# A change to a kernel

A Trainium2 kernel in raw Bass. Each change is traced through the code before it is run; then its result is given, and at the end why.

## The inputs

From the reference program:

~~~python
kernel_name = 'mk_sandwich_d1_jaxref_r8_afa092'
_drawn_inputs = setup_inputs
def setup_inputs(seed: int=0):
    np.random.seed(seed)
    _w = jnp.asarray
    def _L0_attn_setup():
        import jax, jax.numpy as jnp
        import numpy as np
        B, S, E, H = (4, 512, 128, 16)
        D = E // H
        def _phi(x):
            return jax.nn.elu(x) + 1.0
        key = jax.random.key(seed)
        k1, k2, k3 = jax.random.split(key, 3)
        x = jax.random.normal(k1, (B, S, E), dtype=jnp.float32)
        W_qkv = jax.random.normal(k2, (E, 3 * E), dtype=jnp.float32) * E ** (-0.5)
        b_qkv = jnp.zeros((3 * E,), dtype=jnp.float32)
        W_proj = jax.random.normal(k3, (E, E), dtype=jnp.float32) * E ** (-0.5)
        b_proj = jnp.zeros((E,), dtype=jnp.float32)
        return {'x': x, 'W_qkv': W_qkv, 'b_qkv': b_qkv, 'W_proj': W_proj, 'b_proj': b_proj}
    _L0_attn_in = _L0_attn_setup()
    def _L0_ffn_setup():
        import jax, jax.numpy as jnp
        import numpy as np
        EPS = 1e-05
        LN_EPS = 1e-05
        NUM_EXPERTS = 8
        TOP_K = 2
        HIDDEN = 128
        INTER = 256
        def _swiglu(x, wg, wu, wd):
            return jax.nn.silu(x @ wg) * (x @ wu) @ wd
        key = jax.random.key(seed)
        ks = jax.random.split(key, 10)
        B, S, H, I, E = (8, 512, HIDDEN, INTER, NUM_EXPERTS)
        std_h = 1.0 / np.sqrt(H)
        std_i = 1.0 / np.sqrt(I)
        return {'x': jax.random.normal(ks[0], (B, S, H), dtype=jnp.float32), 'ln_scale': jnp.ones((H,), dtype=jnp.float32), 'ln_bias': jnp.zeros((H,), dtype=jnp.float32), 'gate_w': jax.random.normal(ks[1], (E, H), dtype=jnp.float32) * 0.01, 'Wg': jax.random.normal(ks[2], (E, H, I), dtype=jnp.float32) * std_h, 'Wu': jax.random.normal(ks[3], (E, H, I), dtype=jnp.float32) * std_h, 'Wd': jax.random.normal(ks[4], (E, I, H), dtype=jnp.float32) * std_i, 'sWg': jax.random.normal(ks[5], (H, I), dtype=jnp.float32) * std_h, 'sWu': jax.random.normal(ks[6], (H, I), dtype=jnp.float32) * std_h, 'sWd': jax.random.normal(ks[7], (I, H), dtype=jnp.float32) * std_i}
    _L0_ffn_in = _L0_ffn_setup()
    _d = {'L0_attn_x': _L0_attn_in['x'], 'L0_attn_W_qkv': _L0_attn_in['W_qkv'], 'L0_attn_b_qkv': _L0_attn_in['b_qkv'], 'L0_attn_W_proj': _L0_attn_in['W_proj'], 'L0_attn_b_proj': _L0_attn_in['b_proj'], 'L0_ffn_ln_scale': _L0_ffn_in['ln_scale'], 'L0_ffn_ln_bias': _L0_ffn_in['ln_bias'], 'L0_ffn_gate_w': _L0_ffn_in['gate_w'], 'L0_ffn_Wg': _L0_ffn_in['Wg'], 'L0_ffn_Wu': _L0_ffn_in['Wu'], 'L0_ffn_Wd': _L0_ffn_in['Wd'], 'L0_ffn_sWg': _L0_ffn_in['sWg'], 'L0_ffn_sWu': _L0_ffn_in['sWu'], 'L0_ffn_sWd': _L0_ffn_in['sWd']}
    _x0 = _d['L0_attn_x']
    _d['L0_attn_x'] = jax.random.normal(jax.random.fold_in(jax.random.key(seed), 1), (8, 1024, 128), dtype=_x0.dtype)
    del _x0
    return _d
def setup_inputs(seed=0):
    import zlib
    import numpy as np
    out = dict(_drawn_inputs(seed))
    spreads = {'L0_attn_b_qkv': (0.0, 0.1),
     'L0_attn_b_proj': (0.0, 0.1),
     'L0_ffn_ln_scale': (1.0, 0.2),
     'L0_ffn_ln_bias': (0.0, 0.1)}
    factors = {}
    for name, (base, spread) in spreads.items():
        noise = np.random.default_rng([zlib.crc32(name.encode()), seed]).standard_normal(out[name].shape)
        drawn = base * np.exp(spread * noise) if base else spread * noise
        out[name] = jnp.asarray(drawn.astype(out[name].dtype))
    for name, factor in factors.items():
        out[name] = (out[name] * factor).astype(out[name].dtype)
    return out
~~~

## The kernel

This version passes the check below. Parts that the changes do not touch are left out, as marked.

~~~python
import concourse.bass as bass
from concourse import mybir
from contextlib import ExitStack
import math
P = 128
E = 128
B, S = 8, 1024
NT = S // P
HEADS, D = 16, 8
INTER = 256
IC = INTER // P
NE = 8
TOK = B * S
W = 2 * P
# ... lines 15 to 19 left out
TILES = 2
WSLOTS = 4
XDEEP = 4
# ... lines 23 to 27 left out
QU = 8
GROUPS = UNITS // QU
HALF = QU // 2
HALVES = UNITS // HALF
YB = 4
FIRST = 5
WINDOW = 2
N1 = 32
N2 = UNITS - N1
J1 = N1 // QU
# ... lines 38 to 50 left out
ROUTER_AT = tuple(range(43, 59))
PRODUCTS_AT = (40, 47, 58, 66)
# ... lines 53 to 56 left out
LATE = 2
STRAND = 6
SPLIT_STEP = 41
SEVENTH = B - 2
RANKS_OF = {5: SEVENTH, 21: B - 1}
T_AT = (14, 16)
LOGITS_AT = 18
COUNT_AT = 24
X_AHEAD = 3
SLOTS7_FROM = 5
MAIN_FROM = 5
ROUTER_FROM = 18
WEIGHTS_FROM = 21
SLOTS_FROM = 22
TABLE_FROM = 24
U_AFTER = 12
UT_AFTER = (14, 16)
EXP_AFTER = {4: SEVENTH, 20: B - 1}
# ... lines 75 to 81 stand in the diff
C_NORM_FROM = {0: 62, 1: 67}
C_NORM_STEP = 2
PACK_AT = 5
XNT_AT = 6
Q_AT = 6
XN_TILES = {1: range(0, 4), 2: range(4, 6), 4: range(6, 8)}
EXP_AT = 5
KEEP = 2 * NT * E + NT
def program(nc, x, w_qkv, b_qkv, w_proj, b_proj, ln_scale, ln_bias, gate_w, wg, wu, wd, swg, swu, swd, out):
    f32, f32r, bf16, i32 = mybir.dt.float32, mybir.dt.float32r, mybir.dt.bfloat16, mybir.dt.int32
    ALU, ACT, AX = mybir.AluOpType, mybir.ActivationFunctionType, mybir.AxisListType
    ds = bass.ds
    x_v = x.rearrange("b (p t) f -> b p (t f)", t=NT)
    out_v = out.rearrange("b (p t) f -> b p (t f)", t=NT)
    wgu_dram = nc.dram_tensor("wgu_dram", (NE, P, 2 * INTER), f32, kind="Internal").ap()
    slots_dram = nc.dram_tensor("slots_dram", (SLOTS, ROW), f32, kind="Internal").ap()
    routed_dram = nc.dram_tensor("routed_dram", (2 * TOK + PADS, E), f32, kind="Internal").ap()
    routed_v = routed_dram[0:2 * TOK, :].rearrange("(b p t) f -> b p (t f)", b=B, p=P)
    ctx = ExitStack()
    with ctx:
# ... lines 102 to 105 left out
        def sem(name):
            return ctx.enter_context(nc.semaphore(name))
# ... lines 108 to 112 left out
        ident = sb("ident", [P, P])
        ones = sb("ones", [P, P])
        ones_bf = sb("ones_bf", [P, 512], bf16)
# ... lines 116 to 136 left out
        pad_rows = sb("pad_rows", [P, TILES * NE, ROW])
# ... lines 138 to 142 left out
        spare_rows = keep[:, 4:6, :].rearrange("p b n -> p (b n)")[:, 0:TILES * NE * ROW].rearrange("p (e n) -> p e n", n=ROW)
# ... lines 144 to 174 left out
        total_bf = sb("total_bf", [P, NE], bf16)
# ... lines 176 to 188 left out
        xb = [xn, v1]
# ... lines 190 to 195 left out
        cnt = sb("cnt", [P, NE])
# ... lines 197 to 204 left out
        through = sb("through", [P, 1 + NE])
# ... lines 206 to 230 left out
        st_c = sb("st_c", [P, 2 * NT, 6])
        r_c = sb("r_c", [P, 2, 2 * NT])
        bank_t = [pb("bank_t0"), pb("bank_t1")]
        bank_p = [pb("bank_p0"), pb("bank_p1")]
        bank_g = [pb("bank_g0"), pb("bank_g1")]
        bank_h = [pb("bank_h0"), pb("bank_h1")]
        ring = [bank_g[0], bank_h[0], bank_g[1], bank_h[1]]
        w_loaded, sw_loaded, ew_loaded = sem("w_loaded"), sem("sw_loaded"), sem("ew_loaded")
        x_loaded = [sem("x_loaded0"), sem("x_loaded1")]
        consts = sem("consts")
        spares = sem("spares")
        w_out = sem("w_out")
        w_in = [sem(f"w_in{i}") for i in range(WSLOTS)]
        spare_in = sem("spare_in")
        setup = sem("setup")
        setup_ps = sem("setup_ps")
        zero_rows, bias_set, xn_dve = sem("zero_rows"), sem("bias_set"), sem("xn_dve")
# ... lines 248 to 254 stand in the diff
        ssilu, sy_sb = sem("ssilu"), sem("sy_sb")
        silu, y_sb = sem("silu"), sem("y_sb")
        y_normed = sem("y_normed")
        norm_done = sem("norm_done")
        u_dve, u_act, xn_act = sem("u_dve"), sem("u_act"), sem("xn_act")
        logit_read, rank_read = sem("logit_read"), sem("rank_read")
        dve = sem("dve")
        sp_passed = sem("sp_passed")
        dve_passed, pool_passed = sem("dve_passed"), sem("pool_passed")
        att_sb, pq_sb, pk_sb, kvm_sb = sem("att_sb"), sem("pq_sb"), sem("pk_sb"), sem("kvm_sb")
        x1_done = sem("x1_done")
        r_ready, oh_ready, slots_ready, rc_ready = sem("r_ready"), sem("oh_ready"), sem("slots_ready"), sem("rc_ready")
        hid_sb, yi_sb = sem("hid_sb"), sem("yi_sb")
        shid_sb = sem("shid_sb")
        pads_ready, table_ready = sem("pads_ready"), sem("table_ready")
        res_ready = sem("res_ready")
        lane_out = [sem("lane_out0"), sem("lane_out1"), sem("lane_out2"), sem("lane_out3")]
        pads_in = sem("pads_in")
        xb_in = [sem(f"xb_in{i}") for i in range(QU)]
        y_out = [[sem(f"y_out{i}_{t}") for t in range(TILES)] for i in range(YB)]
        stored = sem("stored")
# ... lines 276 to 282 stand in the diff
            return isinstance(b, int)
        def w_unit(i):
            return wgu[0][:, i % WSLOTS, :]
        def pair(b):
            places = [wgu[1][:, i * NE // 2:(i + 1) * NE // 2, :].rearrange("p e n -> p (e n)") for i in range(2)]
            places += [pad_rows[:, :, :].rearrange("p e n -> p (e n)")[:, 0:2 * NT * E], u_rows_[:, :, :, :].rearrange("p a t n -> p (a t n)")[:, 0:2 * NT * E]]
            return places[b % SLOTS_C].rearrange("p (t c n) -> p t c n", c=2, n=E)
        def late(b):
            return is_int(b) and b >= B - LATE
        def uT_at(b):
            return xnT if is_int(b) and b == B - 1 else uT
        def kept(b, a, z):
            return keep[:, ds(b, 1), a:z].rearrange("p b n -> p (b n)")
        def schedule(step):
            for s in range(B):
                step(s, s % 2)
# ... lines 299 to 305 stand in the diff
            return not is_int(b) or 0 <= b < B
        block = ctx.enter_context(nc.Block())
        @block.sync
        def _(sp):
            def load_x(b):
                if b >= 2:
                    sp.wait_ge(x_loaded[b % 2], 16 * (b // 2))
                sp.dma_start(kept(b, 0, NT * E), x_v[b, :, :]).then_inc(x_loaded[b % 2], 16)
            load_x(0)
            sp.dma_start(wqkv[:, :], w_qkv).then_inc(w_loaded, 16)
            for i in range(3):
                sp.dma_start(bias3[i:i + 1, :], b_qkv.rearrange("(a n) -> a n", a=1)).then_inc(w_loaded, 16)
            sp.dma_start(gate_t[:, :], gate_w.rearrange("e f -> f e"), allow_slow_non_contiguous=True).then_inc(w_loaded, 16)
            sp.dma_start(ln_sc[:, :], ln_scale.rearrange("(f a) -> f a", a=1)).then_inc(w_loaded, 16)
            sp.dma_start(ln_bi[:, :], ln_bias.rearrange("(f a) -> f a", a=1)).then_inc(w_loaded, 16)
            load_x(1)
            sp.dma_start(swgu[:, 0:INTER], swg).then_inc(sw_loaded, 16)
            sp.dma_start(swgu[:, INTER:2 * INTER], swu).then_inc(sw_loaded, 16)
# ... lines 324 to 350 left out
            def load_unit(n):
                i = n % QU
                row = sp.value_load(unit_row[0:1, n:n + 1], min_val=0, max_val=SLOTS - W)
                sp.dma_start(xb[i // HALF][:, TILES * (i % HALF):TILES * (i % HALF) + TILES, :],
                             slots_dram[ds(row, W), :].rearrange("(p t) n -> p t n", t=TILES)).then_inc(xb_in[i], 16)
            def load_pads():
                sp.wait_ge(pads_ready, 1)
                for e in range(NE):
                    row = sp.value_load(pad_i[0:1, e:e + 1], min_val=0, max_val=NE * CAP - W)
                    sp.dma_start(slots_dram[ds(row, W), :].rearrange("(p t) n -> p (t n)", t=TILES),
                                 pad_rows[:, TILES * e:TILES * e + TILES, :].rearrange("p t n -> p (t n)")).then_inc(pads_in, 16)
# ... lines 362 to 372 left out
            for lane in lane_out:
                sp.wait_ge(lane, 16 * (2 * NT // LANES) * FIRST)
# ... lines 375 to 380 left out
            for n in range(UNITS - WSLOTS):
                sp.wait_ge(up_ps, n + 1)
                if n + WSLOTS == N1:
# ... lines 384 to 389 left out
                if n + QU < N1 or N1 <= n < UNITS - QU:
                    load_unit(n + QU)
                if n == N1 - 1:
# ... lines 393 to 395 left out
                    for i in range(QU):
                        load_unit(N1 + i)
# ... lines 398 to 406 left out
            for b in range(FIRST, B - 1):
# ... lines 408 to 416 left out
        def _(pool):
# ... lines 418 to 422 left out
            link(g.memset(ident[:, :], 0.0))
            link(g.memset(ones[:, :], 1.0))
            link(g.memset(ones_bf[:, :], 1.0))
# ... lines 426 to 436 left out
            link(g.memset(total_bf[:, :], 0.0))
# ... lines 438 to 449 left out
            link(g.affine_select(out=ident[:, :], in_=ident[:, :], compare_op=ALU.not_equal, fill=1.0, base=0, pattern=[[-1, P]], channel_multiplier=1))
# ... lines 451 to 457 left out
            link(g.iota(spare_rows[:, :, E:E + 1], [[2, TILES * NE], [0, 1]], base=2 * TOK + 2 * NE * W, channel_multiplier=2 * TILES * NE, allow_small_or_imprecise_dtypes=True))
            link(g.iota(pad_rows[:, :, E:E + 1], [[2 * P, TILES * NE], [0, 1]], base=2 * TOK, channel_multiplier=2, allow_small_or_imprecise_dtypes=True))
# ... lines 460 to 462 left out
            def scatter(k, par):
                pool.wait_ge(slots_ready, k + 1)
                for i in range(2 * NT):
                    t, c = divmod(i, 2)
                    at = k * 2 * NT + i
                    if (i % LANES if k < FIRST else i) == 0 and at:
                        for lane in lane_out:
                            pool.wait_ge(lane, 16 * (at // LANES))
                    if k >= FIRST and i >= WINDOW:
# ... lines 472 to 474 left out
            def scatter_y(n):
# ... lines 476 to 478 left out
                for t in range(TILES):
                    pool.wait_ge(y_sb, TILES * n + t + 1)
                    at = TILES * k + t
# ... lines 482 to 493 left out
        def _(pe):
            mm = nc.tensor.matmul
            pe.wait_ge(consts, 1)
            def gate_sums():
                pe.wait_ge(setup_ps, 1)
                mm(bank_h[0][:, 0:NE], ones[:, :], gate_s[:, :], start=True, stop=True)
                mm(bank_h[0][:, NE:2 * NE], ln_bi_w[:, :], gate_t[:, :], start=True, stop=True).then_inc(setup_ps, 1)
            def attn(k, uses):
                pe.wait_ge(kvm_sb, of(k, 1, 1))
                pe.wait_ge(pq_sb, of(k, 2, 2))
                for i in uses:
# ... lines 505 to 508 left out
                    for h in range(2):
                        t = 2 * i + h
                        mm(bank_p[i % 2][:, 256 * h:256 * h + E + HEADS], pqT[:, t * P:(t + 1) * P], kvm[:, :], start=h == 0, stop=False)
                    sums = bank_p[i % 2][:, :].rearrange("p (h n) -> p h n", h=2)[:, :, E:E + HEADS]
                    mm(sums, ones_bf[:, 0:P], eps_z[:, :, :], start=False, stop=True).then_inc(attn_ps, 1)
            def transpose_xn(f):
                pe.wait_ge(xn_act, of(f, 1, 1))
                for i in range(2):
                    if f == 0 and i == 1:
                        pe.wait_ge(xn_dve, 1)
                    if has(f - 2):
# ... lines 520 to 523 left out
                    elif has(f - 1):
# ... lines 525 to 528 left out
                    for t in range(4 * i, 4 * i + 4):
                        last = nc.tensor.transpose(bank_t[i][:, (t % 4) * P:(t % 4 + 1) * P], xn[:, t, 0:E], ident[:, :])
                    last.then_inc(xnT_ps, 1)
            def queries(f):
                for i in range(2):
# ... lines 534 to 536 left out
                    if f == 0:
                        mm(bank_p[i][:, :], wqkv[:, 0:E], xnT[:, i * 512:(i + 1) * 512], start=True, stop=False)
                        pe.wait_ge(bias_set, 1)
                        mm(bank_p[i][:, :], bias_bf[:, 0:E], ones_bf[:, :], start=False, stop=True).then_inc(q_ps, 1)
                    else:
                        mm(bank_p[i][:, :], bias_bf[:, 0:E], ones_bf[:, :], start=True, stop=False)
                        mm(bank_p[i][:, :], wqkv[:, 0:E], xnT[:, i * 512:(i + 1) * 512], start=False, stop=True).then_inc(q_ps, 1)
            def keys_values(f):
                for i in range(4):
# ... lines 546 to 549 left out
                    for h in range(2):
                        t = 2 * i + h
                        o = bank_p[i % 2][:, 256 * h:256 * h + 256]
                        mm(o, ones_bf[:, 0:P], bias_bf[:, E:3 * E], start=True, stop=False)
                        last = mm(o, xnT[:, t * P:(t + 1) * P], wqkv[:, E:3 * E], start=False, stop=True)
                    last.then_inc(kv_ps, 1)
                for t in range(NT):
                    if t % 2 == 0:
                        pe.wait_ge(pk_sb, of(f, 4, t // 2 + 1))
                    last = mm(bank_t[0][:, 0:E + 1], pk[:, t, :], v1[:, t, 0:E + 1], start=t == 0, stop=t == NT - 1)
                last.then_inc(sum_ps, 1)
            def shared(m, par, stage, tiles=range(4)):
# ... lines 562 to 565 left out
                def gate_up(c, which):
                    bank = ring[(k + 2 * c + which) % 4]
                    last = mm(bank[:, :], swgu[:, which * INTER + c * P:which * INTER + (c + 1) * P], uT_at(m)[:, half * 512:(half + 1) * 512], start=True, stop=True)
                    last.then_inc(sup_ps if which else sgate_ps, 1)
# ... lines 570 to 580 left out
                if stage in (2, 5):
                    gate_up(1, 0)
                    if not first:
                        pe.wait_ge(sy_sb, of(m, 2, half))
                    gate_up(1, 1)
                if stage in (4, 6):
                    pe.wait_ge(shid_sb, of(m, 4, 2 * half + 2))
                    for t in tiles:
                        for c in range(IC):
                            last = mm(ring[k % 4][:, t * P:(t + 1) * P], hid_s[:, half, c, t * P:(t + 1) * P], swdn[:, c * E:(c + 1) * E], start=c == 0, stop=c == IC - 1)
                    if t == 3:
                        last.then_inc(sy_ps, 1)
            def transpose_u(k, par, uses):
                for i in uses:
                    pe.wait_ge(u_act if i else u_dve, of(k, 1, 1))
                    if i == 1 and has(k + 1):
                        pe.wait_ge(kvm_sb, of(k, 1, 2))
                    if i == 1 and k == B - 1:
                        pe.wait_ge(uT_sb, 2 * k + 1)
                    for t in range(4 * i, 4 * i + 4):
                        last = nc.tensor.transpose(u_bank(k, i)[:, (t % 4) * P:(t % 4 + 1) * P], u_row[par][:, t, 0:E], ident[:, :])
                    last.then_inc(uT_ps, 1)
            def logits(k):
                for t in range(NT):
                    if t % 4 == 0:
                        pe.wait_ge(uT_sb, of(k, 2, t // 4 + 1))
                    last = mm(bank_t[1][:, t * NE:(t + 1) * NE], uT_at(k)[:, t * P:(t + 1) * P], gate_c[:, :], start=True, stop=True)
                last.then_inc(logit_ps, 1)
# ... lines 609 to 615 stand in the diff
                for s in range(1, NT):
                    mm(o[:, 64 + s * NE:128], ones_bf[:, 0:P], oh[:, 0:(NT - s) * NE], start=False, stop=False)
                mm(o[:, 64:128], ones_bf[:, 0:P], total_bf[:, :].unsqueeze(1).to_broadcast([P, NT, NE]), start=False, stop=True).then_inc(rank_ps, 1)
            def step(s, par):
                m = s - 1
                if has(s):
                    keys_values(s)
                if has(m):
                    transpose_u(m, 1 - par, range(1))
                if has(s):
                    attn(s, range(2))
                own = has(m) and not late(m)
                for stage in range(STAGES):
                    if has(s + 1) and stage == XNT_AT:
                        transpose_xn(s + 1)
                    if own:
                        shared(m, 1 - par, stage, range(2) if stage == STAGES - 1 else range(4))
                    if stage < 2 and has(s):
# ... lines 634 to 640 stand in the diff
                        queries(s + 1)
                    if own and stage == STAGES - 1:
                        shared(m, 1 - par, stage, range(2, 4))
# ... lines 644 to 649 stand in the diff
                    transpose_u(m, m % 2, [T_AT.index(n)])
                if n == LOGITS_AT:
                    pe.wait_ge(uT_sb, 2 * B)
                    logits(m)
                if n in RANKS_OF:
                    ranks(RANKS_OF[n])
                if n == COUNT_AT:
                    pe.wait_ge(oh_ready, B + 1)
                    mm(bank_t[1][:, 128:128 + NE], ones_bf[:, 0:P], total_bf[:, :], start=True, stop=True).then_inc(cnt_ps, 1)
            for _ in range(WARM):
                mm(bank_h[1][:, 0:P], ident[:, :], ident[:, :], start=True, stop=True)
            transpose_xn(0)
            pe.wait_ge(w_loaded, 16 * 7)
            queries(0)
            gate_sums()
            pe.wait_ge(sw_loaded, 16 * 3)
            schedule(step)
# ... lines 667 to 674 left out
            def transpose_x(x_bank_, i, j):
                k = i % QU
                pe.wait_ge(xb_in[k], (j + i // QU) * 16 + 16)
                for t in range(TILES):
                    last = nc.tensor.transpose(x_bank_[:, t * P:(t + 1) * P], xb[k // HALF][:, TILES * (k % HALF) + t, 0:E], ident[:, :])
                last.then_inc(xbT_ps, 1)
            def gate_up(j, n_, i, first):
                pe.wait_ge(w_in[i % WSLOTS], j * (16 * QU // WSLOTS) + 16 * (i // WSLOTS) + 16)
                for bank, which, done, read in ((bank_g, 0, gate_ps, silu), (bank_p, 1, up_ps, hid_sb)):
                    if not first or i >= 2:
                        pe.wait_ge(read, n_ - 1)
                    for c in range(IC):
                        last = mm(bank[i % 2][:, c * W:(c + 1) * W], w_unit(i)[:, which * INTER + c * P:which * INTER + (c + 1) * P], xbT[:, i % XDEEP, :], start=True, stop=True)
                    last.then_inc(done, 1)
            def down(n_, i, e, first):
                if not first:
                    pe.wait_ge(y_sb, TILES * n_ - TILES)
                bank = bank_h[i % 2]
                for t in range(TILES):
                    for c in range(IC):
                        last = mm(bank[:, t * E:(t + 1) * E], hid[:, i % XDEEP, c * W + t * P:c * W + (t + 1) * P],
                                  wdn[:, ds(e, 1), c * E:(c + 1) * E].rearrange("p e n -> p (e n)"), start=c == 0, stop=c == IC - 1)
                last.then_inc(y_ps, 1)
            def group(j, one, first, final):
                e = group_experts()
                for i in range(QU):
                    n_ = j * QU + i
                    if one:
                        last_batch(n_)
                    if not (final and i >= QU - X_AHEAD):
                        pe.wait_ge(xbT_sb, n_ + 3 if one else n_ + 2)
                        transpose_x(bank_t[0 if one else (i + X_AHEAD) % 2], i + X_AHEAD, j)
                    pe.wait_ge(xbT_sb, n_ + 1)
                    gate_up(j, n_, i, first)
                    if i == PACK_AT and not final:
                        load_pack(j + 1)
                    if not first or i >= 2:
                        down(n_ - 2, (i - 2) % QU, e[i - 2], first and one and i < 4)
                return e
            def drain(j, e):
                for i in (QU - 2, QU - 1):
                    n_ = j * QU + i
# ... lines 717 to 729 stand in the diff
                    drain(j, e)
                    pe.wait_ge(silu, MID)
                    pe.wait_ge(y_sb, TILES * MID)
                    late_stages(B - 2)
                    pe.wait_ge(sy_sb, 2 * (B - 1))
            drain(J1 - 1, e)
            pe.wait_ge(silu, N1)
            pe.wait_ge(y_sb, TILES * N1)
            late_stages(B - 1)
            pe.wait_ge(table_ready, 2)
            load_pack(J1)
            for n in range(X_AHEAD):
                if n >= 2:
                    pe.wait_ge(xbT_sb, N1 + n - 1)
                transpose_x(bank_t[n % 2], n, J1)
            pe.wait_ge(sy_sb, 2 * B)
            group(J1, False, True, False)
# ... lines 747 to 751 left out
        def _(act):
            A = nc.scalar.activation
            def xnT_of(f):
                for i in range(2):
                    act.wait_ge(xnT_ps, of(f, 2, i + 1))
                    A(xnT[:, i * 512:(i + 1) * 512], bank_t[i][:, :], ACT.Copy).then_inc(xnT_sb, 1)
# ... lines 758 to 767 left out
            def silu_of(n):
                act.wait_ge(gate_ps, n + 1)
                A(act_g[n % XDEEP], bank_g[n % 2][:, :], ACT.Silu).then_inc(silu, 1)
# ... lines 771 to 789 left out
            def step(s, par):
                if has(s):
                    exps_q(s)
                if has(s - 2) and not late(s - 2):
                    shared(s - 2, par, STAGES - 1)
                if has(s):
                    exps_kv(s)
                k = s - 1
                if has(k):
                    u_of(k, 1 - par)
                    uT_of(k, 0)
                own = has(k) and not late(k)
                for stage in range(STAGES):
                    if has(s + 1) and stage == XNT_AT:
# ... lines 804 to 806 left out
                    if has(k) and stage == 1:
                        uT_of(k, 1)
                    if has(s + 1) and stage in XN_TILES:
# ... lines 810 to 812 left out
            def shared(m, par, stage):
# ... lines 814 to 821 left out
                if stage in (4, 6):
                    act.wait_ge(sy_ps, of(m, 2, half + 1))
                    A(kept(m, (NT + 4 * half) * E, (NT + 4 * half + 4) * E), ring[k % 4][:, :], ACT.Copy).then_inc(sy_sb, 1)
# ... lines 825 to 838 left out
            n_zero = TILES * NE * ROW
# ... lines 840 to 844 left out
            def x_of(n):
                act.wait_ge(xbT_ps, n + 1)
                A(xbT[:, n % XDEEP, :], x_bank(n)[:, 0:W], ACT.Copy).then_inc(xbT_sb, 1)
            def y_of(n):
# ... lines 849 to 856 left out
                for t in range(TILES):
                    at = TILES * k + t
# ... lines 859 to 870 left out
            def units(a, z):
                for n in range(a, a + X_AHEAD):
                    x_of(n)
                for n in range(a, z):
# ... lines 875 to 880 left out
                    if n + X_AHEAD < z:
                        x_of(n + X_AHEAD)
# ... lines 883 to 886 left out
                    for g in early_norm:
                        if n >= C_NORM_FROM[g]:
                            for _ in range(C_NORM_STEP):
                                next(early_norm[g], None)
# ... lines 891 to 893 left out
            act.wait_ge(shid_sb, 4 * (B - LATE))
            act.wait_ge(pq_sb, 2 * B)
            units(0, N1)
            act.wait_ge(hid_sb, N1)
            late_stages(B - 1)
            act.wait_ge(shid_sb, 4 * B)
            units(N1, UNITS)
# ... lines 901 to 904 left out
        def _(dv):
            v = nc.vector
            base, n = [0], [0]
            def inc(ins):
                n[0] += 1
                ins.then_inc(dve, 1)
                return n[0]
            def wait(k=None):
                dv.wait_ge(dve, base[0] + (n[0] if k is None else k))
# ... lines 914 to 970 left out
            def weights_setup():
# ... lines 972 to 977 left out
                for i in range(3):
# ... lines 979 to 982 left out
                    c = inc(v.scalar_tensor_tensor(out=bias_acc[0:3, :], in0=bias_part[0:3, :], scalar=ident[0:3, i:i + 1], in1=bias_acc[0:3, :], op0=ALU.mult, op1=ALU.add))
# ... lines 984 to 990 left out
                v.tensor_copy(gate_b[:, :], bank_h[0][:, NE:2 * NE])
                v.scalar_tensor_tensor(out=gate_c[:, :], in0=bank_h[0][:, 0:NE], scalar=-1.0 / E, in1=gate_s[:, :], op0=ALU.mult, op1=ALU.add).then_inc(setup_ps, 1)
                yield
            def phi(f):
# ... lines 995 to 1006 left out
                v.tensor_tensor(kvm[:, 0:E].rearrange("p (h m) -> p h m", m=D), bank_t[0][:, 0:E].rearrange("p (h m) -> p h m", m=D),
                                head_mask[:, :].unsqueeze(2).to_broadcast([P, HEADS, D]), ALU.mult)
                v.tensor_scalar(kvm[:, E:E + HEADS], head_mask[:, :], bank_t[0][:, E:E + 1], None, ALU.mult).then_inc(kvm_sb, 1)
# ... lines 1010 to 1014 left out
            def products(m, par):
                for half in range(2):
                    for c in range(2):
                        count = of(m, 4, 2 * half + c + 1)
                        dv.wait_ge(ssilu, count)
                        dv.wait_ge(sup_ps, count)
                        if not (is_int(m) and m == 0):
                            dv.wait_ge(sy_ps, of(m, 2, half - 1))
                        v.tensor_tensor(hid_s[:, half, c, :], act_s[:, c, :], ring[(par * 2 + half + 2 * c + 1) % 4][:, :], ALU.mult).then_inc(shid_sb, 1)
                        yield
            def attention(f):
                for i in range(4):
# ... lines 1027 to 1031 left out
                    for h in range(2):
                        last = v.tensor_tensor(att[:, 2 * i + h, :].rearrange("p (h m) -> p h m", m=D), a[:, h, 0:E].rearrange("p (h m) -> p h m", m=D),
                                               zr[:, i % 2, h, :].unsqueeze(2).to_broadcast([P, HEADS, D]), ALU.mult)
                    last.then_inc(att_sb, 1)
                    yield
                dv.wait_ge(att_sb, of(f, 4, 4))
            def residual(k, par):
                x1 = kept(k, 0, NT * E).rearrange("p (t n) -> p t n", n=E)
                for t in range(NT):
                    last = v.scalar_tensor_tensor(out=x1[:, t, :], in0=att[:, t, :], scalar=r_a[:, t:t + 1], in1=kept(k, t * E, (t + 1) * E), op0=ALU.mult, op1=ALU.add)
                    if t < NT - 1:
                        yield
                last.then_inc(x1_done, 1)
# ... lines 1045 to 1073 left out
            def u_rows(k, par):
# ... lines 1075 to 1080 left out
                for t in range(NT // 2):
                    last = v.tensor_scalar(u_row[par][:, t, 0:E], kept(k, t * E, (t + 1) * E), r_r[par][:, NT + t:NT + t + 1], nb_r[par][:, t:t + 1], ALU.mult, ALU.add)
                    if t < NT // 2 - 1:
                        yield
                last.then_inc(u_dve, 1)
# ... lines 1086 to 1095 left out
            def router(m, par):
                dv.wait_ge(logit_ps, of(m, 1, 1))
                c = inc(v.tensor_tensor(lg[:, :, :], bank_t[1][:, 0:NT * NE].rearrange("p (t e) -> p t e", e=NE), bc(r_4[:, :]), ALU.mult))
# ... lines 1099 to 1143 left out
                yield
            def weights(m, par):
                dv.wait_ge(r_done, of(m, 1, 1))
                c = inc(v.tensor_reduce(esum[:, :], r_exp[:, :, 0:NE], AX.X, ALU.add))
                yield
                wait(c)
                c = inc(v.scalar_tensor_tensor(out=den[:, :], in0=esum[:, :], scalar=EPS, in1=r_exp[:, :, NE], op0=ALU.mult, op1=ALU.add))
                yield
                wait(c)
                c = inc(v.tensor_scalar(den[:, :], den[:, :], 1.0, None, ALU.add))
                yield
                wait(c)
                c = inc(v.reciprocal(u_row[par][:, :, E + 2], den[:, :]))
                yield
                wait(c)
                v.scalar_tensor_tensor(out=u_row[par][:, :, E + 3], in0=r_exp[:, :, NE], scalar=-1.0, in1=u_row[par][:, :, E + 2], op0=ALU.add, op1=ALU.mult).then_inc(slots_ready, 1)
                yield
# ... lines 1161 to 1168 stand in the diff
                c = inc(v.tensor_tensor(total[:, :], total[:, :], total_new[:, :], ALU.add))
                yield
                wait(c)
                inc(v.tensor_copy(total_bf[:, :], total[:, :]))
                inc(v.tensor_tensor(oh1[:, :, :], oh1[:, :, :], pos[:, :, :], ALU.mult))
                c = inc(v.tensor_tensor(oh2[:, :, :], oh2[:, :, :], pos[:, :, :], ALU.mult))
                yield
                wait(c)
                inc(v.tensor_reduce(slot_f[:, 0:NT], oh1[:, :, :], AX.X, ALU.add))
                c = inc(v.tensor_reduce(slot_f[:, NT:2 * NT], oh2[:, :, :], AX.X, ALU.add))
                yield
                wait(c)
                inc(v.tensor_copy(slot_i[par][:, :], slot_f[:, :]))
                yield
            def main(s, par):
                if has(s - 1):
                    yield from residual(s - 1, 1 - par)
                    yield from norms(s - 1, s + 1 if has(s + 1) else None, 1 - par)
                    yield from u_rows(s - 1, 1 - par)
                if has(s):
# ... lines 1189 to 1195 left out
            def nothing():
                return iter(())
            def numbers(a, z):
# ... lines 1199 to 1205 left out
                inc(v.tensor_scalar(unit_ei[:, at], unit_w[:, at], float(NE - 1), None, ALU.min))
                c = inc(v.tensor_scalar(unit_e[:, u], unit_w[:, at], float(NE - 1), None, ALU.min))
                yield
                wait(c)
                n_g = (z - a) // QU
                c = inc(v.tensor_tensor(own_terms[:, groups, :], unit_e[:, u].rearrange("p (g u) -> p g u", u=QU), powers[:, :].unsqueeze(1).to_broadcast([P, n_g, QU]), ALU.mult))
                yield
                wait(c)
                inc(v.tensor_reduce(own_f[:, groups], own_terms[:, groups, :], AX.X, ALU.add))
                before = unit_e[:, at].rearrange("p (g u) -> p g u", u=QU)
                c = inc(v.scalar_tensor_tensor(out=before_i[:, groups], in0=before[:, :, 1], scalar=float(NE), in1=before[:, :, 0], op0=ALU.mult, op1=ALU.add))
                yield
                wait(c)
                inc(v.tensor_copy(own_i[:, groups], own_f[:, groups]))
                c = inc(v.tensor_scalar(before_i[:, groups], before_i[:, groups], 3 * QU, None, ALU.logical_shift_left))
                yield
                wait(c)
# ... lines 1223 to 1229 stand in the diff
                wait(c)
                c = inc(v.tensor_scalar(tl_s[:, :], tl_i[:, :], 8, None, ALU.arith_shift_right))
                yield
                wait(c)
                c = inc(v.tensor_copy(tl[:, :], tl_s[:, :]))
                yield
                wait(c)
                inc(v.tensor_scalar(gain[:, :], tl[:, 0:NE], float(-W), float(CAP + (1 << SHIFT)), ALU.mult, ALU.add))
                c = inc(v.tensor_tensor(tl8[:, :, :], lower8[:, :, :], tl[:, 0:NE].unsqueeze(1).to_broadcast([P, NE, NE]), ALU.mult))
                yield
                wait(c)
                c = inc(v.tensor_reduce(cum[:, :], tl8[:, :, :], AX.X, ALU.add))
                yield
                wait(c)
                p1 = past[:, 0:N1 * NE].rearrange("p (u e) -> p u e", e=NE)
                c1 = inc(v.tensor_scalar(through[:, 1:1 + NE], cum[:, :], float(N1), None, ALU.min))
                c = inc(v.tensor_tensor(p1, unit_no[:, 0:N1].unsqueeze(2).to_broadcast([P, N1, NE]),
                                     cum[:, :].unsqueeze(1).to_broadcast([P, N1, NE]), ALU.is_ge))
                yield
                wait(c1)
                c1 = inc(v.tensor_tensor(length[:, NE:2 * NE], through[:, 1:1 + NE], through[:, 0:NE], ALU.subtract))
                wait(c)
                c = inc(v.tensor_tensor(p1, p1, gain[:, :].unsqueeze(1).to_broadcast([P, N1, NE]), ALU.mult))
                yield
                wait(c1)
                inc(v.scalar_tensor_tensor(out=starts[:, 0:NE], in0=length[:, NE:2 * NE], scalar=float(W), in1=expert_key[:, :], op0=ALU.mult, op1=ALU.add))
                inc(v.scalar_tensor_tensor(out=starts[:, NE:2 * NE], in0=tl[:, NE:2 * NE], scalar=float(W), in1=expert_key[:, :], op0=ALU.mult, op1=ALU.add))
                inc(v.tensor_tensor(length[:, 0:NE], tl[:, NE:2 * NE], length[:, NE:2 * NE], ALU.subtract))
                wait(c)
                c = inc(v.tensor_reduce(pk_sum[:, 0:N1], p1, AX.X, ALU.add))
                yield
                wait(c)
                c = inc(v.scalar_tensor_tensor(out=pk_i[:, 0:N1], in0=unit_no[:, 0:N1], scalar=float(W), in1=pk_sum[:, 0:N1], op0=ALU.mult, op1=ALU.add))
                yield
                wait(c)
                yield from numbers(0, N1)
            def table2():
                dv.wait_ge(cnt_ps, 1)
                c = inc(v.tensor_copy(cnt[:, :], bank_t[1][:, 128:128 + NE]))
                yield
                wait(c)
                inc(v.tensor_tensor(pad_f[:, :], cnt[:, :], region[:, :], ALU.add))
                inc(v.tensor_scalar(tl_i[:, 0:NE], cnt2[:, :], float(W - 1), None, ALU.add))
                c = inc(v.tensor_scalar(tl_i[:, NE:2 * NE], cnt[:, :], float(W - 1), None, ALU.add))
# ... lines 1274 to 1305 left out
                c = inc(v.tensor_reduce(pk_sum[:, N1:UNITS], p2, AX.X, ALU.add))
                yield
                wait(c)
                c = inc(v.scalar_tensor_tensor(out=pk_i[:, N1:UNITS], in0=first_row[:, :], scalar=key[:, 0:1], in1=pk_sum[:, N1:UNITS], op0=ALU.add, op1=ALU.add))
                yield
                wait(c)
                yield from numbers(N1, UNITS)
            def closing(m, tail):
                yield from slots(m, m % 2)
                for _ in tail:
                    yield
                dv.wait_ge(slots_ready, B)
                v.tensor_copy(total_bf[:, :], total[:, :]).then_inc(oh_ready, 1)
                yield
            def second_last(m):
                yield from slots(m, m % 2)
                yield from weights(m, m % 2)
            def some(strand, count):
                for _ in range(count):
# ... lines 1325 to 1330 stand in the diff
                        (x_first(1, 1) if is_int(s) and s == 0 else x_stats(s + 2, par) if has(s + 2) else nothing(), X_STATS_AT),
# ... lines 1332 to 1339 stand in the diff
                            next(side[1][0], None)
# ... lines 1341 to 1346 stand in the diff
                    yield i
                assert s <= SEVENTH or not any(next(strand, None) for strand, _ in side)
                for strand, _ in side:
                    for _ in strand:
                        pass
            for _ in x_first(0, 0):
                pass
            dv.wait_ge(norm_done, 1)
            for t in range(NT // 2, NT):
                last = v.tensor_scalar(xn[:, t, 0:E], kept(0, t * E, (t + 1) * E), r_r[0][:, 2 * NT + t:2 * NT + t + 1], nb_r[0][:, NT + t:NT + t + 1], ALU.mult, ALU.add)
            last.then_inc(xn_dve, 1)
            for _ in weights_setup():
                pass
            for s in range(B - 1):
                for _ in step(s, s % 2):
                    pass
            seventh = step(B - 1, (B - 1) % 2)
            for i in seventh:
                if i == SPLIT_STEP - 1:
                    break
            def tails(h):
                j, half, place = h // 2, h % 2, h % (2 * YB)
                x_ = xb[half]
                for k in range(half * HALF, (half + 1) * HALF):
                    dv.wait_ge(xb_in[k], j * 16 + 16)
# ... lines 1372 to 1374 left out
                own = unit_ef[:, h * HALF:(h + 1) * HALF].unsqueeze(2).to_broadcast([P, HALF, TILES])
                c = inc(v.tensor_tensor(other[:, place, :].rearrange("p (u t) -> p u t", t=TILES), x_[:, :, E + 1].rearrange("p (u t) -> p u t", t=TILES), own, ALU.not_equal))
# ... lines 1377 to 1439 left out
            def last_stage():
                yield from c_sums(0)
                for g in range(C_HELD):
                    sums = c_sums(g + 1) if g + 1 < C_HELD else iter(())
                    adds = c_add(0, n[0]) if g == C_HELD - 1 else iter(())
                    for i, _ in enumerate(c_scale(g)):
                        next(sums, None)
                        if i in C_ADD_AT:
                            next(adds, None)
# ... lines 1449 to 1458 left out
                for g in range(C_HELD, len(C_GROUPS)):
                    sums = c_sums(g + 1) if g < last_g else iter(())
                    for _ in c_scale(g):
                        next(sums, None)
# ... lines 1463 to 1472 left out
            pieces = [(0, seventh, min(RANKS_OF)), (SLOTS7_FROM, second_last(SEVENTH), T_AT[0]), (MAIN_FROM, main(B, B % 2), T_AT[0]),
                      (ROUTER_FROM, router(m, m % 2), max(RANKS_OF)), (WEIGHTS_FROM, some(tail, 4), N1),
                      (SLOTS_FROM, closing(m, tail), COUNT_AT), (TABLE_FROM, table2(), PADS_AFTER)]
            dv.wait_ge(sy_ps, 2 * (B - LATE))
            def strand(n_):
                steps = STRAND
                while pieces and n_ >= pieces[0][0] and steps:
                    steps -= 1
                    if next(pieces[0][1], pieces) is pieces:
                        assert n_ < pieces[0][2]
                        pieces.pop(0)
            for n_ in range(N1):
                unit(n_)
                strand(n_)
                if n_ == MID - 1:
                    dv.wait_ge(y_ps, MID)
                    for _ in products(B - 2, B % 2):
# ... lines 1490 to 1492 left out
            dv.wait_ge(y_ps, N1)
            for _ in products(B - 1, (B - 1) % 2):
# ... lines 1495 to 1498 left out
            for n_ in range(N1, UNITS):
                unit(n_)
                for _ in range(C_STRAND):
                    if n_ >= C_FROM and not held:
                        held = next(rest)
# ... lines 1504 to 1522 left out
~~~

## The check

Each version is built for the chip and then run in the instruction-level simulator with its race detector on. The run must end, and the outputs must be finite and agree with the reference within bounds. A version can fail by a data race, a semaphore race, a deadlock, NaN or inf, wrong values, a read of memory that it has not written, or a refusal by the build. The simulator fills memory that was never written with NaN and refuses most reads of bytes that still belong to an earlier tile. The race detector takes semaphore waits and drains, with what follows from them, as order. Queue order serves between TensorE's matmuls and transposes, except in the row-tile case below; on another engine it does not order a compute instruction's write after an earlier compute instruction's read, whatever the distance. It also counts as data races, when nothing orders them, two engines on one PSUM bank and 32-partition quadrant, reads included; two matmuls from different row tiles of one tiling mode into one bank and quadrant; and two Pool instructions in which different Q7 cores both read or both write the same 16 partitions, the cores being counted from each operand's start partition. A wait on an engine's compute instruction covers its earlier compute instructions. Most reads of SBUF or PSUM bytes last written under another tensor's name are refused, padding included.

## Change 1, to the kernel above

~~~diff
--- before.py
+++ after.py
@@ -75,7 +75,7 @@
 SCATTER_AFTER = (4, 20)
 MID = 8
 PADS_AFTER = 27
-TABLE1_AT = tuple(range(1, 36, 2))
+TABLE1_AT = {FIRST + 1: tuple(range(46, 64, 2)), FIRST + 2: tuple(range(1, 16))}
 C_LOAD_AT = (51, 53, 55, 57, 59)
 C_FROM = 53
 C_STRAND = 3
@@ -248,7 +248,7 @@
         attn_ps, xnT_ps, q_ps, kv_ps, sum_ps = sem("attn_ps"), sem("xnT_ps"), sem("q_ps"), sem("kv_ps"), sem("sum_ps")
         uT_ps, logit_ps, rank_ps = sem("uT_ps"), sem("logit_ps"), sem("rank_ps")
         gate_ps, up_ps, y_ps, xbT_ps = sem("gate_ps"), sem("up_ps"), sem("y_ps"), sem("xbT_ps")
-        cnt_ps = sem("cnt_ps")
+        cnt_ps, count_ps = sem("cnt_ps"), sem("count_ps")
         sgate_ps, sup_ps, sy_ps = sem("sgate_ps"), sem("sup_ps"), sem("sy_ps")
         xnT_sb, q_exp, kv_exp, uT_sb, r_done = sem("xnT_sb"), sem("q_exp"), sem("kv_exp"), sem("uT_sb"), sem("r_done")
         xbT_sb = sem("xbT_sb")
@@ -276,7 +276,6 @@
         minus_set = sem("minus_set")
         pair_in = [sem(f"pair_in{i}") for i in range(SLOTS_C)]
         pair_sum, pair_read = sem("pair_sum"), sem("pair_read")
-        count1 = sem("count1")
         def of(b, n, k=0):
             return b * n + k
         def is_int(b):
@@ -299,7 +298,8 @@
         def u_bank(k, i):
             return bank_t[1 if is_int(k) and k == B - 1 else 1 - i]
         def x_bank(n):
-            return bank_t[0 if n < N1 else n % 2]
+            return FIRST_BANKS[n] if n < X_AHEAD else bank_t[0 if n < N1 else n % 2]
+        FIRST_BANKS = (bank_h[0], bank_h[1], bank_g[1])
         def y_bank(n):
             return bank_h[n % 2]
         def has(b):
@@ -609,7 +609,7 @@
             def ranks(m):
                 pe.wait_ge(oh_ready, of(m, 1, 1))
                 o = bank_t[1]
-                if m in (FIRST, B - 1):
+                if m == B - 1:
                     mm(o[:, 128:128 + NE], ones_bf[:, 0:P], total_bf[:, :], start=True, stop=True)
                 oh = oh_bf[:, :, :].rearrange("p t e -> p (t e)")
                 mm(o[:, 64:128], tri[:, :], oh, start=True, stop=False)
@@ -634,7 +634,11 @@
                         attn(s, range(stage + 2, stage + 3))
                     if stage == 1 and has(m):
                         transpose_u(m, 1 - par, range(1, 2))
+                        if s == B - 1:
+                            first_rows()
                         logits(m)
+                        if m == FIRST:
+                            mm(bank_t[1][:, 128:128 + NE], ones_bf[:, 0:P], total_bf[:, :], start=True, stop=True).then_inc(count_ps, 1)
                     if has(m) and stage == RANK_AT and m < SEVENTH:
                         ranks(m)
                     if has(s + 1) and stage == Q_AT:
@@ -644,6 +648,13 @@
             def late_stages(m):
                 for stage in range(STAGES):
                     shared(m, m % 2, stage)
+            def first_rows():
+                pe.wait_ge(sy_sb, 2 * (B - LATE))
+                for n in range(X_AHEAD):
+                    pe.wait_ge(xb_in[n], 16)
+                    for t in range(TILES):
+                        last = nc.tensor.transpose(x_bank(n)[:, t * P:(t + 1) * P], xb[0][:, TILES * n + t, 0:E], ident[:, :])
+                    last.then_inc(xbT_ps, 1)
             def last_batch(n):
                 m = B - 1
                 if n in T_AT:
@@ -717,13 +728,8 @@
                     pe.wait_ge(hid_sb, n_ + 1)
                     down(n_, i, e[i], False)
             load_pack(0)
-            pe.wait_ge(sy_sb, 2 * (B - LATE))
             pe.wait_ge(att_sb, 4 * B)
             pe.wait_ge(uT_sb, 2 * (B - 1))
-            for n in range(X_AHEAD):
-                if n:
-                    pe.wait_ge(xbT_sb, n)
-                transpose_x(bank_t[0], n, 0)
             for j in range(J1):
                 e = group(j, True, j * QU in (0, MID), j == J1 - 1)
                 if (j + 1) * QU == MID:
@@ -1161,8 +1167,6 @@
             def slots(m, par):
                 dv.wait_ge(rank_ps, of(m, 1, 1))
                 wait(total_at[0])
-                if m == FIRST:
-                    v.tensor_copy(cnt[:, :], bank_t[1][:, 128:128 + NE]).then_inc(count1, 1)
                 if m == B - 1:
                     inc(v.tensor_copy(cnt2[:, :], bank_t[1][:, 128:128 + NE]))
                 v.tensor_tensor(pos[:, :, :], bank_t[1][:, 64:128].rearrange("p (t e) -> p t e", e=NE), per_e(region[:, :]), ALU.add).then_inc(rank_read, 1)
@@ -1223,7 +1227,10 @@
                 v.tensor_tensor(unit_pack[:, groups], own_i[:, groups], before_i[:, groups], ALU.bitwise_or).then_inc(table_ready, 1)
                 wait()
             def table1():
-                dv.wait_ge(count1, 1)
+                dv.wait_ge(count_ps, 1)
+                c = inc(v.tensor_copy(cnt[:, :], bank_t[1][:, 128:128 + NE]))
+                yield
+                wait(c)
                 inc(v.tensor_scalar(tl_i[:, 0:NE], cnt[:, :], 0.0, None, ALU.add))
                 c = inc(v.tensor_scalar(tl_i[:, NE:2 * NE], cnt[:, :], float(W - 1), None, ALU.add))
                 yield
@@ -1325,6 +1332,7 @@
                     next(strand)
                     yield
             phi_1 = phi(1)
+            table_1 = table1()
             def step(s, par):
                 phis = phi_1 if s == 1 else phi(s) if has(s) else nothing()
                 side = [(phis, PHI_1_AT if s == 1 else PHI_AT),
@@ -1332,8 +1340,7 @@
                         (weights(s - 2, par) if has(s - 2) and not late(s - 2) else nothing(), WEIGHTS_AT),
                         (router(s - 1, 1 - par) if has(s - 1) else nothing(), ROUTER_AT),
                         (slots(s - 1, 1 - par) if has(s - 1) and s <= SEVENTH else nothing(), SLOTS_AT),
-                        (products(s - 1, 1 - par) if has(s - 1) and not late(s - 1) else nothing(), PRODUCTS_AT),
-                        (table1() if s == FIRST + 2 else nothing(), TABLE1_AT)]
+                        (products(s - 1, 1 - par) if has(s - 1) and not late(s - 1) else nothing(), PRODUCTS_AT)]
                 if is_int(s) and s == 0:
                     for _ in side[0][0]:
                         for _ in range(FIRST_XNORM):
@@ -1341,6 +1348,8 @@
                 for i, _ in enumerate(main(s, par)):
                     if s == 0 and i in PHI_NEXT_AT:
                         next(phi_1)
+                    if i in TABLE1_AT.get(s, ()):
+                        next(table_1, None)
                     for strand, at in side:
                         if i in at:
                             next(strand, None)
~~~

### Trace

1. Hunks in order.
 - `TABLE1_AT` becomes a dict: step 6 at 46, 48..62 and step 7 at 1..15.
 - A new semaphore `count_ps` appears and `count1` goes.
 - `x_bank(n)` for n < 3 becomes `bank_h[0]`, `bank_h[1]`, `bank_g[1]`.
 - `ranks` keeps its count matmul only for m == 7.
 - PE `step` gains `first_rows()` at s == 7. After `logits(5)` it gains a matmul of `total_bf` into `bank_t[1][:, 128:136]` with `count_ps`.
 - `first_rows` waits on `sy_sb` 12 and `xb_in[n]` 16, then transposes three units and raises `xbT_ps`.
 - The prologue before `for j in range(J1)` loses three transposes and the `sy_sb` wait.
 - DVE `slots(5)` loses the `cnt` copy. `table1` gains it behind `count_ps`.
 - `table_1` becomes a separate generator, advanced inside `step` ahead of the side strands.

2. Names. `FIRST_BANKS` is assigned after `x_bank` is defined, in the same function, and is read only when `x_bank` is called from the engine bodies. It is bound by then. `table_1` exists before `step` is called. Every `count1` user in the diff is replaced. `next(table_1, None)` tolerates exhaustion. Closed.

3. Does the count matmul see the right `total_bf`? The old place was `ranks(5)`, where `total_bf` held batches 0..4. The new place is PE step s = 6, m = 5, after `logits(5)`.
 - `slots(4)` runs in DVE step 5, and the trailing `for _ in strand: pass` drains it there.
 - PE `transpose_u(5)` waits `u_dve` >= 6, raised by `u_rows(5)` in DVE step 6, later on the same engine. A wait on that instruction covers the earlier `total_bf` write.
 - The next write, in `slots(5)`, comes after `dv.wait_ge(rank_ps, 6)`, and `rank_ps` 6 follows the count matmul on PE.
 - The value is therefore the same, ordered on both sides.

4. Who else is on bank_t[1] at that moment? PE order at stage 1 of step 6 is: `transpose_u(5, par, range(1, 2))`, then `logits(5)` whose last matmul does `last.then_inc(logit_ps, 1)` (value 6), then at once `mm(bank_t[1][:, 128:128 + NE], ...).then_inc(count_ps, 1)`. No wait stands between the last two.
 - On DVE, `router(5)` starts with `dv.wait_ge(logit_ps, of(m, 1, 1))`, value 6, and then `v.tensor_tensor(lg..., bank_t[1][:, 0:NT * NE]...)`.
 - `logit_ps` 6 fires when the last logits matmul completes, so the router's read may start while the count matmul is still writing columns 128..135.
 - Both accesses span 128 partitions of one 2 KiB bank. The columns differ (0..63 against 128..135). The Trainium skill, on the PSUM buffer page, says a TensorE write and a VectorE read collide by bank and quadrant even at disjoint columns.

5. Could something on DVE close it? The read would have to come after a wait on the count matmul or on a later PE instruction. `ROUTER_AT` is 43..58, so the router's wait and read both run at i = 43, before its first yield. `table_1` is first advanced at i = 46, where `dv.wait_ge(count_ps, 1)` stands. That wait comes after the read.
 - `products(5)` is advanced at 40 and 47. At 40 it waits `ssilu` and `sup_ps` for `of(5, 4, 1)` = 21, plus `sy_ps` 9. Count 21 belongs to chunk c = 0. The chunk c = 1 calls, `gate_up(1, 0)` and `gate_up(1, 1)`, are in stage 2, after the count matmul, and serve count 22. In stage 1 `shared` is called before `logits`. So the waits at 40 name PE work from before the count matmul.
 - Attention(6) waits on `attn_ps`. `attn(s, range(stage + 2, stage + 3))` runs in stages 0 and 1, above `logits`. That too is earlier.
 - `slots(5)` waits `rank_ps`, whose `ranks(5)` needs `oh_ready` 6, raised only after the router. That is later.
 - Some DVE lines (1189 to 1195, `phi`) are left out. Their printed neighbours concern batch 6 keys and attention, which PE issues before this point.

6. Could PE be held until the read is over? The router read's completion is what `oh_ready` (and `logit_read`) stands for. Formerly `ranks(5)` began with `pe.wait_ge(oh_ready, 6)` before its count matmul, so the removed placement carried that guard. The new matmul has no wait at all. The last wait before it is `uT_sb` 12 inside `logits`, an ACT event that precedes the router's read. The pair is unordered in both directions.

7. `first_rows` at s = 7. For m = 6, `late(6)` is true, so `own` is false and no `shared` call uses the ring. `sy_sb` 12 shows that ACT has read the last ring bank of batch 5, and `sy_ps` 12 before it follows `shid_sb` 24, so the `products(5)` reads of the ring are done. Banks h0, h1 and g1 are free.
 - Readers: `x_of(0..2)` on ACT through `x_bank`.
 - Overwriters: `gate_up` of unit 1 into `bank_g[1]` follows the wait `xbT_sb` >= 4 at i = 1. `down(0)` into `bank_h[0]` comes at i = 2, behind `xbT_sb` >= 5. Both cover the copies.
 - The removed `pe.wait_ge(xbT_sb, n)` protected `bank_t[0]` between transposes. Three distinct banks make it unnecessary, and i = 0 waits `xbT_sb` >= 3.

8. Could `first_rows` hang? It needs `xb_in[0..2]`, hence table 1 from DVE step 7 at i <= 15 and the SP loads. `xn` was last read by `transpose_xn(7)`, done in step 6. SP's remaining waits before the first loads are left out, so this stays undecided. Nothing printed makes a cycle.

9. Does `table_1` finish? The visible yields are the count copy, `tl_i`, `tl_s`, `tl`, two for gain and `cum`, three for `p1` and `pk_sum`, `pk_i`, and then those of `numbers`, well below the 7 + 15 = 22 advances (`main(6)` ends at i = 58). The `wait(c)` numbers come from one in-order DVE counter, so interleaving only makes waits stronger. `cnt` is written and then read behind `wait(c)`. Closed.

10. Weighing. The finding is the unguarded count matmul in `bank_t[1]`, placed after the increment that releases the router's read of the same bank. A detector that goes by order rather than timing should report it in step 6, before `first_rows` in step 7. The values themselves would be right, and nothing suggests a build refusal. The forecast is a data race: a PSUM bank conflict between the TensorE write and the VectorE read.

Verdict before the run: it fails with a data race (chance of passing: 7 in 100).

### Result

The version failed with a data race.

~~~text
PsumBankConflict: PSUM bank conflict (core 0): DVE READ(bank_t1) and the earlier PE WRITE(bank_t1) both use PSUM bank 1, partitions 0-31, and nothing orders them: the earlier instruction is PE instruction #626 and engine DVE is only synchronized with PE instructions through #625.
Prior Instruction I-4440 :  PE Matmult out=[dt.float32@bank_t1_set+128:[[512, 128], [1, 8]]] in=[dt.bfloat16@total_bf_set:[[8, 128], [1, 8]], dt.bfloat16@ones_bf_set:[[512, 128], [1, 128]]] start_tensor_calc=True stop_tensor_calc=True tile_size=(128, 128) tile_position=(0, 0)  update:S[count_ps]++1
Current Instruction I-9042 : DVE TensorTensor wait:S[logit_ps]>=6 out=[dt.float32@lg_set:[[64, 128], [1, 64]]] in=[dt.float32@bank_t1_set:[[512, 128], [1, 64]], dt.float32@r_4_set:[[8, 128], [1, 8], [0, 8]]] op=AluOpType.mult  update:S[dve]++1
~~~

## Trying a fix

Steps 4 to 6 of the trace found this fault. PE instruction #626, the count matmul at `bank_t1` offset 128, raises `count_ps`. The DVE read of columns 0 to 63 waits only for `logit_ps` 6, raised by #625. The matmul must precede that increment, yet follow the `uT_sb` waits in `logits`.

~~~diff
--- before.py
+++ after.py
@@ -249,5 +249,5 @@
         uT_ps, logit_ps, rank_ps = sem("uT_ps"), sem("logit_ps"), sem("rank_ps")
         gate_ps, up_ps, y_ps, xbT_ps = sem("gate_ps"), sem("up_ps"), sem("y_ps"), sem("xbT_ps")
-        cnt_ps, count_ps = sem("cnt_ps"), sem("count_ps")
+        cnt_ps = sem("cnt_ps")
         sgate_ps, sup_ps, sy_ps = sem("sgate_ps"), sem("sup_ps"), sem("sy_ps")
         xnT_sb, q_exp, kv_exp, uT_sb, r_done = sem("xnT_sb"), sem("q_exp"), sem("kv_exp"), sem("uT_sb"), sem("r_done")
@@ -606,4 +606,6 @@
                         pe.wait_ge(uT_sb, of(k, 2, t // 4 + 1))
                     last = mm(bank_t[1][:, t * NE:(t + 1) * NE], uT_at(k)[:, t * P:(t + 1) * P], gate_c[:, :], start=True, stop=True)
+                if k == FIRST:
+                    last = mm(bank_t[1][:, 128:128 + NE], ones_bf[:, 0:P], total_bf[:, :], start=True, stop=True)
                 last.then_inc(logit_ps, 1)
             def ranks(m):
@@ -638,6 +640,4 @@
                             first_rows()
                         logits(m)
-                        if m == FIRST:
-                            mm(bank_t[1][:, 128:128 + NE], ones_bf[:, 0:P], total_bf[:, :], start=True, stop=True).then_inc(count_ps, 1)
                     if has(m) and stage == RANK_AT and m < SEVENTH:
                         ranks(m)
@@ -1102,4 +1102,6 @@
             def router(m, par):
                 dv.wait_ge(logit_ps, of(m, 1, 1))
+                if m == FIRST:
+                    inc(v.tensor_copy(cnt[:, :], bank_t[1][:, 128:128 + NE]))
                 c = inc(v.tensor_tensor(lg[:, :, :], bank_t[1][:, 0:NT * NE].rearrange("p (t e) -> p t e", e=NE), bc(r_4[:, :]), ALU.mult))
                 yield
@@ -1228,8 +1230,5 @@
                 wait()
             def table1():
-                dv.wait_ge(count_ps, 1)
-                c = inc(v.tensor_copy(cnt[:, :], bank_t[1][:, 128:128 + NE]))
-                yield
-                wait(c)
+                wait()
                 inc(v.tensor_scalar(tl_i[:, 0:NE], cnt[:, :], 0.0, None, ALU.add))
                 c = inc(v.tensor_scalar(tl_i[:, NE:2 * NE], cnt[:, :], float(W - 1), None, ALU.add))
~~~

`logit_ps` 6 now completes after both the logits and the count, so both DVE reads of `bank_t[1]` follow every PE write. The copy into `cnt` goes ahead of the router's own read at 43, so later PE waits on the router likely cover it too; `table1` starts at 46 with `wait()`. The early table and `first_rows` remain as changed. The remaining risk is in the left-out SP waits, where a hang or an unordered load into `xb` could have been hidden. Chance of passing: 66 in 100.

The patched version passed the check.

The run confirms the order for the simulator; the patched version was not run on a chip. It cures the fault. The separate `count_ps` is given up, and the copy into `cnt` moves to `router`. "must precede that increment" is too strong: a `count_ps` wait before the router's read would also serve, and only the first `uT_sb` wait is needed. "follow every PE write" is false: `ranks(5)` writes later. The forecast guessed at left-out waits.

## Why change 1 failed

The deciding rule, in the Trainium skill's page on PSUM, goes by bank and 32-partition quadrant. A wait on a PE matmul's increment covers that matmul and the earlier ones, not the next.

Before the change the count matmul stood in `ranks(5)`, behind the `oh_ready` wait, and `slots(5)` copied the count only after its `rank_ps` wait.

A chip would be harmed whenever the two accesses overlap: the skill page gives `PSUM_COLLISION`, status 1004 and mostly wrong data for colliding reads. Whether they would overlap in time was not tested.

The trace in hindsight. The forecast before the first run was right. Step 4 decided it, with steps 5 and 6. Step 5 rested partly on left-out DVE lines, and the message settles that nothing there orders the pair. Step 8 left a possible hang in `first_rows` undecided. The patched version keeps `first_rows` and the new `x_bank` choices and passed the check, which settles steps 7 and 8 for the simulator. Step 9's "well below" 22 advances relies on lines of `numbers` that are left out: 10 yields are printed in the failing version's `table1` before it, and the total cannot be counted from the page.

To carry over. When a matmul is added or moved into a PSUM bank that another engine reads, check whether it is issued before the increment that releases that reader. If it is not, the pair needs an order, for example a wait of the reader for the matmul or a later compute instruction of its engine, or a wait of the matmul for the read. Different columns, or a separate semaphore that the other engine waits on only after its read, do not order the pair.
